# Attention head loop: re-ordered work within a step on the tensor, scalar and vector engines, with a new projection schedule

A Trainium2 kernel in raw Bass, reviewed for correctness before it was run.

## The reference

~~~python
import numpy as np
import jax
import jax.numpy as jnp
def _softmax(x, axis=-1):
    return jax.nn.softmax(x, axis=axis)
def _gelu(x):
    return jax.nn.gelu(x, approximate=True)
def _silu(x):
    return jax.nn.silu(x)
def _sigmoid(x):
    return jax.nn.sigmoid(x)
def _layernorm(x, axis=-1, eps=1e-05):
    m = jnp.mean(x, axis=axis, keepdims=True)
    v = jnp.var(x, axis=axis, keepdims=True)
    return (x - m) / jnp.sqrt(v + eps)
def _scatter_add(tgt, idx, src, axis=0):
    return tgt.at[idx].add(src)
def _segment_sum(src, seg, n):
    return jax.ops.segment_sum(src, seg, n)
kernel_name = 'mk_seq_preln_d2_jaxref_r8_7f4aa4'
def setup_inputs(seed: int=0):
    np.random.seed(seed)
    _w = jnp.asarray
    def _L0_attn_setup():
        import math
        import jax, jax.numpy as jnp
        import numpy as np
        HIDDEN = 128
        NUM_HEADS = 16
        NUM_QUERIES = 2
        NUM_Q_HEADS = NUM_HEADS * NUM_QUERIES
        HEAD_DIM = 64
        Q_DIM = NUM_Q_HEADS * HEAD_DIM
        KV_DIM = NUM_HEADS * HEAD_DIM
        BATCH, SEQ = (4, 128)
        def _alibi_slopes(num_heads: int) -> np.ndarray:
            closest_pow2 = 2 ** int(math.floor(math.log2(num_heads)))
            base = 2.0 ** (-2.0 ** (-(math.log2(closest_pow2) - 3)))
            powers = np.arange(1, closest_pow2 + 1, dtype=np.float32)
            slopes = base ** powers
            if closest_pow2 != num_heads:
                extra_base = 2.0 ** (-2.0 ** (-(math.log2(2 * closest_pow2) - 3)))
                extra_powers = np.arange(1, 2 * (num_heads - closest_pow2) + 1, 2, dtype=np.float32)
                slopes = np.concatenate([slopes, extra_base ** extra_powers])
            return slopes[:num_heads].astype(np.float32)
        ALIBI_SLOPES = jnp.asarray(_alibi_slopes(NUM_Q_HEADS))
        key = jax.random.key(seed)
        k1, k2, k3 = jax.random.split(key, 3)
        inputs = jax.random.normal(k1, (BATCH, SEQ, HIDDEN), dtype=jnp.float32)
        W_qkv = jax.random.normal(k2, (HIDDEN, Q_DIM + 2 * KV_DIM), dtype=jnp.float32) * (1.0 / math.sqrt(HIDDEN))
        W_out = jax.random.normal(k3, (Q_DIM, HIDDEN), dtype=jnp.float32) * (1.0 / math.sqrt(Q_DIM))
        return {'inputs': inputs, 'W_qkv': W_qkv, 'W_out': W_out}
    _L0_attn_in = _L0_attn_setup()
    def _L0_ffn_setup():
        import jax, jax.numpy as jnp
        import numpy as np
        DIM = 128
        HIDDEN = 384
        SCALE = 1.0 / 127.0
        def _dequant(w_int, dtype):
            return w_int.astype(dtype) * jnp.asarray(SCALE, dtype)
        key = jax.random.key(seed)
        k_x, k_g, k_u, k_d = jax.random.split(key, 4)
        x = jax.random.normal(k_x, (4, 256, DIM), dtype=jnp.float32)
        w_gate = jax.random.randint(k_g, (HIDDEN, DIM), -127, 128, dtype=jnp.int32)
        w_up = jax.random.randint(k_u, (HIDDEN, DIM), -127, 128, dtype=jnp.int32)
        w_down = jax.random.randint(k_d, (DIM, HIDDEN), -127, 128, dtype=jnp.int32)
        return {'x': x, 'w_gate': w_gate, 'w_up': w_up, 'w_down': w_down}
    _L0_ffn_in = _L0_ffn_setup()
    def _L1_attn_setup():
        import jax, jax.numpy as jnp
        import numpy as np
        DIM = 128
        HEADS = 16
        HEAD_DIM = 64
        key = jax.random.key(seed)
        ks = jax.random.split(key, 6)
        inner = HEADS * HEAD_DIM
        s = 0.02
        return {'x': jax.random.normal(ks[0], (2, 256, DIM), dtype=jnp.float32), 'Wq': jax.random.normal(ks[1], (DIM, inner), dtype=jnp.float32) * s, 'Wk': jax.random.normal(ks[2], (DIM, inner), dtype=jnp.float32) * s, 'Wv': jax.random.normal(ks[3], (DIM, inner), dtype=jnp.float32) * s, 'Wo': jax.random.normal(ks[4], (inner, DIM), dtype=jnp.float32) * s, 'bo': jax.random.normal(ks[5], (DIM,), dtype=jnp.float32) * s}
    _L1_attn_in = _L1_attn_setup()
    def _L1_ffn_setup():
        import jax, jax.numpy as jnp
        import numpy as np
        CAPACITY_FACTOR = 1.25
        key = jax.random.key(seed)
        ks = jax.random.split(key, 6)
        B, S, H, E = (4, 512, 128, 8)
        scale = 1.0 / np.sqrt(H)
        return {'tokens': jax.random.normal(ks[0], (B, S, H), dtype=jnp.float32), 'gate_w': jax.random.normal(ks[1], (E, H), dtype=jnp.float32) * scale, 'w1': jax.random.normal(ks[2], (E, H, H), dtype=jnp.float32) * scale, 'b1': jax.random.normal(ks[3], (E, H), dtype=jnp.float32) * 0.01, 'w2': jax.random.normal(ks[4], (E, H, H), dtype=jnp.float32) * scale, 'b2': jax.random.normal(ks[5], (E, H), dtype=jnp.float32) * 0.01}
    _L1_ffn_in = _L1_ffn_setup()
    _d = {'L0_attn_inputs': _L0_attn_in['inputs'], 'L0_attn_W_qkv': _L0_attn_in['W_qkv'], 'L0_attn_W_out': _L0_attn_in['W_out'], 'L0_ffn_w_gate': _L0_ffn_in['w_gate'], 'L0_ffn_w_up': _L0_ffn_in['w_up'], 'L0_ffn_w_down': _L0_ffn_in['w_down'], 'L1_attn_Wq': _L1_attn_in['Wq'], 'L1_attn_Wk': _L1_attn_in['Wk'], 'L1_attn_Wv': _L1_attn_in['Wv'], 'L1_attn_Wo': _L1_attn_in['Wo'], 'L1_attn_bo': _L1_attn_in['bo'], 'L1_ffn_gate_w': _L1_ffn_in['gate_w'], 'L1_ffn_w1': _L1_ffn_in['w1'], 'L1_ffn_b1': _L1_ffn_in['b1'], 'L1_ffn_w2': _L1_ffn_in['w2'], 'L1_ffn_b2': _L1_ffn_in['b2']}
    _x0 = _d['L0_attn_inputs']
    _d['L0_attn_inputs'] = jax.random.normal(jax.random.fold_in(jax.random.key(seed), 1), (2, 1024, 128), dtype=_x0.dtype)
    del _x0
    return _d
def reference(L0_attn_inputs, L0_attn_W_qkv, L0_attn_W_out, L0_ffn_w_gate, L0_ffn_w_up, L0_ffn_w_down, L1_attn_Wq, L1_attn_Wk, L1_attn_Wv, L1_attn_Wo, L1_attn_bo, L1_ffn_gate_w, L1_ffn_w1, L1_ffn_b1, L1_ffn_w2, L1_ffn_b2):
    def _L0_attn_ref(inputs, W_qkv, W_out):
        import math
        import jax, jax.numpy as jnp
        import numpy as np
        HIDDEN = 128
        NUM_HEADS = 16
        NUM_QUERIES = 2
        NUM_Q_HEADS = NUM_HEADS * NUM_QUERIES
        HEAD_DIM = 64
        Q_DIM = NUM_Q_HEADS * HEAD_DIM
        KV_DIM = NUM_HEADS * HEAD_DIM
        BATCH, SEQ = (4, 128)
        def _alibi_slopes(num_heads: int) -> np.ndarray:
            closest_pow2 = 2 ** int(math.floor(math.log2(num_heads)))
            base = 2.0 ** (-2.0 ** (-(math.log2(closest_pow2) - 3)))
            powers = np.arange(1, closest_pow2 + 1, dtype=np.float32)
            slopes = base ** powers
            if closest_pow2 != num_heads:
                extra_base = 2.0 ** (-2.0 ** (-(math.log2(2 * closest_pow2) - 3)))
                extra_powers = np.arange(1, 2 * (num_heads - closest_pow2) + 1, 2, dtype=np.float32)
                slopes = np.concatenate([slopes, extra_base ** extra_powers])
            return slopes[:num_heads].astype(np.float32)
        ALIBI_SLOPES = jnp.asarray(_alibi_slopes(NUM_Q_HEADS))
        B, S, _ = inputs.shape
        qkv = inputs @ W_qkv
        q = qkv[..., :Q_DIM].reshape(B, S, NUM_Q_HEADS, HEAD_DIM).transpose(0, 2, 1, 3)
        k = qkv[..., Q_DIM:Q_DIM + KV_DIM].reshape(B, S, NUM_HEADS, HEAD_DIM).transpose(0, 2, 1, 3)
        v = qkv[..., Q_DIM + KV_DIM:].reshape(B, S, NUM_HEADS, HEAD_DIM).transpose(0, 2, 1, 3)
        k = jnp.repeat(k, NUM_QUERIES, axis=1)
        v = jnp.repeat(v, NUM_QUERIES, axis=1)
        pos = jnp.arange(S)
        rel = (pos[None, :] - pos[:, None]).astype(jnp.float32)
        bias = ALIBI_SLOPES[:, None, None] * rel[None, :, :]
        scores = jnp.einsum('bhqd,bhkd->bhqk', q, k) / math.sqrt(HEAD_DIM)
        scores = scores + bias[None]
        causal = pos[:, None] >= pos[None, :]
        scores = jnp.where(causal[None, None], scores, -jnp.inf)
        attn = jax.nn.softmax(scores, axis=-1)
        out = jnp.einsum('bhqk,bhkd->bhqd', attn, v)
        out = out.transpose(0, 2, 1, 3).reshape(B, S, Q_DIM)
        return out @ W_out
    def _L0_ffn_ref(x, w_gate, w_up, w_down):
        import jax, jax.numpy as jnp
        import numpy as np
        DIM = 128
        HIDDEN = 384
        SCALE = 1.0 / 127.0
        def _dequant(w_int, dtype):
            return w_int.astype(dtype) * jnp.asarray(SCALE, dtype)
        wg = _dequant(w_gate, x.dtype)
        wu = _dequant(w_up, x.dtype)
        wd = _dequant(w_down, x.dtype)
        gate = jnp.einsum('bsd,hd->bsh', x, wg)
        up = jnp.einsum('bsd,hd->bsh', x, wu)
        h = jax.nn.silu(gate) * up
        return jnp.einsum('bsh,dh->bsd', h, wd)
    def _L1_attn_ref(x, Wq, Wk, Wv, Wo, bo):
        import jax, jax.numpy as jnp
        import numpy as np
        DIM = 128
        HEADS = 16
        HEAD_DIM = 64
        N, S, _ = x.shape
        scale = 1.0 / np.sqrt(HEAD_DIM).astype(np.float32)
        q = (x @ Wq).reshape(N, S, HEADS, HEAD_DIM).transpose(0, 2, 1, 3)
        k = (x @ Wk).reshape(N, S, HEADS, HEAD_DIM).transpose(0, 2, 1, 3)
        v = (x @ Wv).reshape(N, S, HEADS, HEAD_DIM).transpose(0, 2, 1, 3)
        logits = jnp.einsum('nhid,nhjd->nhij', q, k) * scale
        causal = 1000000000.0 * (jnp.tril(jnp.ones((S, S), dtype=logits.dtype)) - 1.0)
        logits = logits + causal[None, None, :, :]
        attn = jax.nn.softmax(logits, axis=-1)
        out = jnp.einsum('nhij,nhjd->nhid', attn, v)
        out = out.transpose(0, 2, 1, 3).reshape(N, S, HEADS * HEAD_DIM)
        return out @ Wo + bo
    def _L1_ffn_ref(tokens, gate_w, w1, b1, w2, b2):
        import jax, jax.numpy as jnp
        import numpy as np
        CAPACITY_FACTOR = 1.25
        B, S, H = tokens.shape
        E = gate_w.shape[0]
        N = B * S
        cap = int(CAPACITY_FACTOR * N / E)
        x = tokens.reshape(N, H)
        probs = jax.nn.softmax(x @ gate_w.T, axis=-1)
        top2_w, top2_idx = jax.lax.top_k(probs, 2)
        a_e = top2_idx.reshape(-1)
        a_w = top2_w.reshape(-1)
        tok_id = jnp.arange(2 * N) // 2
        counts = jnp.bincount(a_e, length=E)
        keep = counts <= cap
        valid = keep[a_e]
        onehot = jax.nn.one_hot(a_e, E, dtype=jnp.int32)
        pos = jnp.take_along_axis(jnp.cumsum(onehot, axis=0) - 1, a_e[:, None], axis=1)[:, 0]
        p = jnp.where(valid, jnp.minimum(pos, cap - 1), cap)
        x_a = x[tok_id]
        buf = jnp.zeros((E, cap + 1, H), dtype=x.dtype).at[a_e, p].set(x_a)
        h = jax.nn.silu(jnp.einsum('ech,efh->ecf', buf, w1) + b1[:, None, :])
        y = jnp.einsum('ecf,egf->ecg', h, w2) + b2[:, None, :]
        contrib = y[a_e, p] * (a_w * valid.astype(x.dtype))[:, None]
        out = contrib.reshape(N, 2, H).sum(axis=1)
        return out.reshape(B, S, H)
    x = L0_attn_inputs
    x = x + _L0_attn_ref(_layernorm(x, axis=-1), L0_attn_W_qkv, L0_attn_W_out)
    x = x + _L0_ffn_ref(_layernorm(x, axis=-1), L0_ffn_w_gate, L0_ffn_w_up, L0_ffn_w_down)
    x = x + _L1_attn_ref(_layernorm(x, axis=-1), L1_attn_Wq, L1_attn_Wk, L1_attn_Wv, L1_attn_Wo, L1_attn_bo)
    x = x + _L1_ffn_ref(_layernorm(x, axis=-1), L1_ffn_gate_w, L1_ffn_w1, L1_ffn_b1, L1_ffn_w2, L1_ffn_b2)
    return x
_drawn_inputs = setup_inputs
def setup_inputs(seed=0):
    import zlib
    import numpy as np
    out = dict(_drawn_inputs(seed))
    spreads = {}
    factors = {'L1_attn_Wq': 32.754,
     'L1_attn_Wk': 32.809,
     'L1_attn_Wv': 32.09,
     'L1_attn_Wo': 31.902,
     'L1_attn_bo': 64.0}
    for name, (base, spread) in spreads.items():
        noise = np.random.default_rng([zlib.crc32(name.encode()), seed]).standard_normal(out[name].shape)
        drawn = base * np.exp(spread * noise) if base else spread * noise
        out[name] = jnp.asarray(drawn.astype(out[name].dtype))
    for name, factor in factors.items():
        out[name] = (out[name] * factor).astype(out[name].dtype)
    return out
~~~

## The kernel before

This version passed the check below.

Parts that the change does not touch are left out, as marked.

~~~python
import numpy as np
import concourse.bass as bass
from concourse import mybir
from contextlib import ExitStack
F32 = mybir.dt.float32
F32R = mybir.dt.float32r
I32 = mybir.dt.int32
ALU = mybir.AluOpType
ACT = mybir.ActivationFunctionType
AX = mybir.AxisListType
P = 128
C = 128
BATCH = 2
SEQ = 1024
TOK = BATCH * SEQ
NT = TOK // P
QT = SEQ // P
D = 64
KVH = 16
FH = 384
E = 8
SCORE_BANKS = [[0], [1], [0], [2], [0, 1], [1, 2], [0, 1], [1, 2]]
LAG = 3
CAP = int(1.25 * TOK / E)
EPS = 1e-5
MASKED = -1e34
LANES = 4
# ... lines 28 to 30 left out
class Core:
    def __init__(self, nc, ctx):
        self.nc = nc
        def sb(name, shape, dt=F32):
            return ctx.enter_context(nc.sbuf_tensor(name, shape, dt))
        def ps(name, cols):
            return ctx.enter_context(nc.psum_tensor(name, [P, cols], F32))
# ... lines 38 to 43 left out
        self.O = ps("O", 512)
        self.PJ = ps("PJ", 512)
def wait_apart(eng, sem, value, passed):
    wait(eng, sem, value)
    if not isinstance(value, int):
        eng.sem_inc(passed, 1)
def wait(eng, sem, value):
    if isinstance(value, int) and value <= 0:
        return
    eng.wait_ge(sem, value)
class Norm:
    def __init__(self, core, ctx, name, exact):
        nc = core.nc
        self.core, self.exact = core, exact
        def sb(n, shape, dt=F32):
            return ctx.enter_context(nc.sbuf_tensor(f"{name}_{n}", shape, dt))
        def sem(n):
            return ctx.enter_context(nc.semaphore(f"{name}_{n}"))
# ... lines 62 to 81 left out
    STEPS = NT // LANES
    def vector(self, dve, hi=None, lo=None):
# ... lines 84 to 89 left out
        for g in range(self.STEPS + 1):
# ... lines 91 to 93 left out
            if g >= 1:
                s = slice((g - 1) * LANES, g * LANES)
                dve.wait_ge(self.summed, g)
                nc.vector.tensor_scalar(self.neg_mean[:, s], self.sum[:, s], -1.0 / C, None, ALU.mult)\
                    .then_inc(self.mean_ready, 1)
        def var(half):
            s = slice(half * NT // 2, (half + 1) * NT // 2)
            dve.wait_ge(self.squared, (half + 1) * self.STEPS // 2)
            nc.vector.tensor_scalar(self.var[:, s], self.squares[:, s], 1.0 / C, EPS, ALU.mult, ALU.add)\
                .then_inc(self.var_ready, 1)
        def scale(half):
            s = slice(half * NT // 2, (half + 1) * NT // 2)
            dve.wait_ge(self.std_ready, half + 1)
            then(nc.vector.reciprocal(self.rstd[:, s], self.std[:, s]))
            then(nc.vector.tensor_tensor(self.tmp[:, s], self.rstd[:, s], self.rstd[:, s], ALU.mult))
            then(nc.vector.tensor_tensor(self.tmp[:, s], self.tmp[:, s], self.var[:, s], ALU.mult))
            then(nc.vector.tensor_scalar(self.tmp[:, s], self.tmp[:, s], -0.5, 1.5, ALU.mult, ALU.add))
            then(nc.vector.tensor_tensor(self.rstd[:, s], self.rstd[:, s], self.tmp[:, s], ALU.mult))
            if half == 0:
                var(1)
            for t in range(s.start, s.stop):
# ... lines 115 to 123 left out
        var(0)
        for half in range(2):
            scale(half)
            if not self.exact:
                rest(2 * half)
                rest(2 * half + 1)
    def scalar(self, act):
        nc = self.core.nc
        def sqrt(half):
            s = slice(half * NT // 2, (half + 1) * NT // 2)
            act.wait_ge(self.var_ready, half + 1)
            nc.scalar.activation(self.std[:, s], self.var[:, s], ACT.Sqrt).then_inc(self.std_ready, 1)
        for g in range(self.STEPS):
            act.wait_ge(self.mean_ready, g + 1)
            for t in range(g * LANES, (g + 1) * LANES):
                tile = nc.scalar.activation(self.xn[:, t, :], self.core.x[:, t, :], ACT.Square,
                                            bias=self.neg_mean[:, t:t + 1], accum_out=self.squares[:, t:t + 1])
            tile.then_inc(self.squared, 1)
            if g == self.STEPS // 2:
                sqrt(0)
        sqrt(1)
    def round(self, act, hi=None):
        nc = self.core.nc
        for g in range(self.STEPS):
            act.wait_ge(self.turned, g + 1)
            out = self.xT if self.exact else hi
            nc.scalar.activation(out[:, g * 512:(g + 1) * 512], self.core.TP[g % 2][:], ACT.Copy)\
                .then_inc(self.rounded, 1)
    def tensor(self, pe, steps=range(NT // LANES)):
        nc = self.core.nc
        for g in steps:
            pe.wait_ge(self.xn_ready, g + 1)
            if g >= 2:
                pe.wait_ge(self.rounded if self.exact else self.split, g - 1)
            for n in range(LANES):
                last = nc.tensor.transpose(self.core.TP[g % 2][:, n * P:(n + 1) * P],
                                           self.xn[:, g * LANES + n, :], self.core.ident[:])
            last.then_inc(self.turned, 1)
class Attention:
    def __init__(self, core, ctx, name, nq, w_q, w_k, w_out, slopes):
        nc = core.nc
        self.core, self.nq, self.name = core, nq, name
        self.w_q, self.w_k, self.w_out = w_q, w_k, w_out
        self.alibi = slopes is not None
        self.n = 2 * nq * QT
        self.groups = self.n // 4
        self.chunks = 12 * self.n // QT
        self.parts = 1 + nq
        self.proj = 2 * self.parts
        self.when = {2: [2, 4, 6, 10, 12, 15], 1: [1, 3, 5, 6]}[nq]
        self.weights_step = self.when[-1]
        def sb(n, shape, dt=F32):
            return ctx.enter_context(nc.sbuf_tensor(f"{name}_{n}", shape, dt))
        def sem(n):
            return ctx.enter_context(nc.semaphore(f"{name}_{n}"))
        self.xh = sb("xh", [P, TOK], F32R)
        self.xl = sb("xl", [P, TOK], F32R)
        self.V = sb("V", [P, NT, KVH * D])
        if self.alibi:
            self.rel = sb("rel", [P, SEQ])
            self.slopes = sb("slopes", [P, nq * KVH])
            self.slope = sb("slope", [P, nq])
        self.bias = [sb(f"bias{h}", [P, SEQ]) for h in range(nq if self.alibi else 1)]
        self.raw_qk = sb("raw_qk", [P, self.parts, D])
        self.raw_out = sb("raw_out", [P, nq, C])
        self.w_proj = sb("w_proj", [P, self.parts, 2, 2, D], F32R)
        self.w_o = sb("w_o", [P, nq, C])
        self.qk_loaded = sem("qk_loaded")
        self.out_loaded = sem("out_loaded")
        self.w_hi = sem("w_hi")
        self.w_lo = sem("w_lo")
        self.w_o_ready = sem("w_o_ready")
        self.v_hi = sem("v_hi")
        self.v_lo = sem("v_lo")
        self.bias_ready = sem("bias_ready")
        self.slope_ready = sem("slope_ready")
        self.passed = sem("passed")
        self.pool_passed = sem("pool_passed")
        self.pj_done = sem("pj_done")
        self.pj_hi = sem("pj_hi")
        self.pj_lo = sem("pj_lo")
        self.scored = sem("scored")
        self.maxed = sem("maxed")
        self.exped = sem("exped")
        self.turned = sem("turned")
        self.p_hi = sem("p_hi")
        self.p_lo = sem("p_lo")
        self.valued = sem("valued")
        self.o_copied = sem("o_copied")
        self.out_done = sem("out_done")
        self.recip_done = sem("recip_done")
        self.added = sem("added")
    def loop_memory(self, ctx):
        nc, name, nq = self.core.nc, self.name, self.nq
        def sb(n, shape, dt=F32):
            return ctx.enter_context(nc.sbuf_tensor(f"{name}_{n}", shape, dt))
        self.KH = [sb(f"KH{b}", [P, SEQ], F32R) for b in range(2)]
        self.KL = [sb(f"KL{b}", [P, SEQ], F32R) for b in range(2)]
        self.Q = [[sb(f"Q{b}{h}", [P, SEQ], F32R) for h in range(nq)] for b in range(2)]
        self.VS = [sb(f"VS{b}", [P, QT, 2, D], F32R) for b in range(2)]
        self.prob = [sb(f"prob{i}", [P, SEQ]) for i in range(4)]
        self.neg_max = sb("neg_max", [P, 4])
# ... lines 226 to 231 left out
    def place(self, s):
        s %= self.n
        return s // (self.nq * QT), (s // QT) % self.nq, s % QT
    def first_chunk(self, s):
        t = s % QT
        return (s // QT) * 12 + (t if t < 4 else 4 + 2 * (t - 4))
    def score_banks(self, s):
        return SCORE_BANKS[s % QT]
    def score_columns(self, s):
        first = min(self.score_banks(s)) * 512
        return self.core.scores[:, first:first + (s % QT + 1) * P]
    def bank_freed(self, s, bank):
        return max(k for k in range(s - 4, s) if bank in self.score_banks(k)) + 1
    def end_chunk(self, s):
        return self.first_chunk(s) + (1 if s % QT < 4 else 2)
    def at(self, i, per_turn, count):
        return i * per_turn + count
    def projections(self, s, last):
        half = self.n // 2
        phase, k = s // half, s % half
        if s >= self.n or (phase == 1 and last) or k not in self.when:
            return None
        return 1 - phase, self.when.index(k)
    def steps(self, first, last):
        for s in range(self.n + (LAG + 4 if last else 0)):
            def live(k):
                return k < self.n and (k >= 0 or not first)
            yield s, live
    def first_bank(self, m):
        return self.core.scores[:, (m % 3) * 512:(m % 3 + 1) * 512]
# ... lines 262 to 264 left out
    def load(self, sp, j):
# ... lines 266 to 274 left out
        rows = w_out[bass.ds(j * (nq * D), nq * D), :].rearrange("(h d) c -> d h c", d=D)
        for half in range(2):
            sp.dma_start(self.raw_out[half * D:(half + 1) * D, :, :], rows)\
                .then_inc(self.out_loaded, 16)
    def sync(self, sp):
        with sp.Fori(1, KVH) as j:
            self.load(sp, j)
    def pool_w_lo(self, pool, j, before):
# ... lines 283 to 286 left out
        for twice in range(2):
            last = nc.gpsimd.tensor_tensor(self.w_proj[:, :, 1, twice, :], self.raw_qk[:],
                                           self.w_proj[:, :, 0, twice, :].bitcast(F32), ALU.subtract)
        last.then_inc(self.w_lo, 1)
        return self.w_lo, j + 1
    def pool_bias(self, pool, j, h, freed, count, before):
# ... lines 293 to 302 left out
    def gpsimd(self, pool):
        nc, n, nq = self.core.nc, self.n, self.nq
        PJ = 2 * self.proj
        def v_lo(j, b, count, before):
            wait(pool, *before)
            wait(pool, self.v_hi, count)
            nc.gpsimd.tensor_tensor(self.VS[b][:, :, 1, :], self.V[:, b * QT:(b + 1) * QT, bass.ds(j * D, D)],
                                    self.VS[b][:, :, 0, :].bitcast(F32), ALU.subtract).then_inc(self.v_lo, 1)
            return self.v_lo, count
# ... lines 312 to 317 left out
        def project_lo(b, m, event, before):
# ... lines 319 to 328 left out
            return self.pj_lo, event + 1
        def turn(i, last, before):
            for s in range(n):
                if pj := self.projections(s, last):
                    phase = s // (n // 2)
                    before = project_lo(*pj, self.at(i, PJ, self.proj * (1 + phase) + pj[1]), before)
                if s == 1 and nq == 2:
                    before = self.pool_bias(pool, i, 1, self.at(i, n, 0), self.at(i, nq, 2), before)
                if s == 7:
                    before = w_o(i, self.at(i, self.groups, 0), before)
                if s == 6:
                    before = v_lo(i, 1, self.at(i, 2, 2), before)
                if last:
                    continue
                if s == self.weights_step:
                    before = self.pool_w_lo(pool, i + 1, before)
                if s == n // 2 + 6:
                    before = v_lo(i + 1, 0, self.at(i, 2, 3), before)
                if self.alibi and s == n - (nq - 1) * QT + 2:
                    before = self.pool_bias(pool, i + 1, 0, self.at(i, n, n - (nq - 1) * QT), self.at(i, nq, nq + 1), before)
        before = (self.pj_lo, 0)
        for m in range(self.proj):
            before = project_lo(0, m, m, before)
        before = v_lo(0, 0, 1, before)
        turn(0, False, before)
        def end_of_turn(i):
            late_projection = self.when[-1] > 6
            return (self.pj_lo, self.at(i, PJ, self.proj)) if late_projection else (self.v_lo, self.at(i, 2, 1))
        with pool.Fori(1, KVH - 1) as i:
            turn(i, False, end_of_turn(i))
        turn(KVH - 1, True, end_of_turn(KVH - 1))
    def act_w_hi(self, act, j, freed):
        nc = self.core.nc
        wait(act, self.qk_loaded, (j + 1) * 32)
        wait(act, self.pj_done, freed)
        for twice in range(2):
            last = nc.scalar.activation(self.w_proj[:, :, 0, twice, :], self.raw_qk[:], ACT.Copy)
        last.then_inc(self.w_hi, 1)
    def scalar(self, act):
        nc, n, nq = self.core.nc, self.n, self.nq
        G, CH, PJ = self.groups, self.chunks, 2 * self.proj
        def v_hi(j, b, freed):
            wait(act, self.valued, freed)
            nc.scalar.activation(self.VS[b][:, :, 0, :], self.V[:, b * QT:(b + 1) * QT, bass.ds(j * D, D)],
                                 ACT.Copy).then_inc(self.v_hi, 1)
        def project_hi(b, m, event, freed, bank=self.core.PJ):
            part, cols = self.part_of(b, m)
            wait(act, self.pj_done, event + 1)
            wait(act, self.scored, freed)
            out = self.KH[b] if part == 0 else self.Q[b][part - 1]
            nc.scalar.activation(out[:, cols], bank[:], ACT.Copy)
            wait(act, self.pj_lo, event - 1)
            rows = slice(0, P) if part == 0 else slice(D, P)
            nc.scalar.activation(self.pj_copy[m % 2][rows, :], bank[rows, :], ACT.Copy).then_inc(self.pj_hi, 1)
        def round_probs(i, e, c):
            b, h, t = self.place(e)
            g = t // 4
            wait(act, self.turned, self.at(i, CH, c + 1))
            if t % 4 == 0:
                wait(act, self.valued, self.at(i, G, e // 4 - 1))
            k0 = 4 * (c - self.first_chunk(e))
            nk = min(4, t + 1 - k0)
            nc.scalar.activation(self.PH[g][:, k0:k0 + nk, (t % 4) * P:(t % 4 + 1) * P],
                                 self.core.TP[c % 3][:, 0:nk * P].rearrange("p (k q) -> p k q", q=P),
                                 ACT.Copy).then_inc(self.p_hi, 1)
        def turn(i, first, last):
            for s, live in self.steps(first, last):
                if live(s - LAG):
                    round_probs(i, s - LAG, self.first_chunk(s - LAG))
                e = s - 1
                if live(e):
                    b, h, t = self.place(e)
                    nk = (t + 1) * P
                    wait(act, self.maxed, self.at(i, n, e + 1))
                    nc.scalar.activation(self.prob[e % 4][:, 0:nk], self.prob[e % 4][:, 0:nk], ACT.Exp,
                                         bias=self.neg_max[:, e % 4:e % 4 + 1], scale=-1.0,
                                         accum_out=self.row_sum[:, e % 16:e % 16 + 1]).then_inc(self.exped, 1)
                e = s - LAG - 3
                if e % 4 == 3 and live(e):
                    q = e // 4
                    wait(act, self.valued, self.at(i, G, q + 1))
                    wait(act, self.out_done, self.at(i, G, q - 1))
                    nc.scalar.activation(self.o_sb[q % 2][:], self.core.O[:], ACT.Copy).then_inc(self.o_copied, 1)
                if pj := self.projections(s, last):
                    phase = s // (n // 2)
                    project_hi(*pj, self.at(i, PJ, self.proj * (1 + phase) + pj[1]),
                               self.at(i, n, phase * (n // 2)))
                if live(s - LAG):
                    for c in range(self.first_chunk(s - LAG) + 1, self.end_chunk(s - LAG)):
                        round_probs(i, s - LAG, c)
                if s == 6:
                    v_hi(i, 1, self.at(i, G, 0))
                if s == self.weights_step and not last:
                    self.act_w_hi(act, i + 1, self.at(i, PJ, 2 * self.proj))
                if s == n // 2 + 6 and not last:
                    v_hi(i + 1, 0, self.at(i, G, G // 2))
        for m in range(self.proj):
            project_hi(0, m, m, 0, self.first_bank(m))
        v_hi(0, 0, 0)
        turn(0, True, False)
        with act.Fori(1, KVH - 1) as i:
            turn(i, False, False)
        turn(KVH - 1, False, True)
    def vector(self, dve):
        nc, n, nq = self.core.nc, self.n, self.nq
        G, CH, PJ = self.groups, self.chunks, 2 * self.proj
        def rest_of_probs(i, e, c):
            b, h, t = self.place(e)
            g = t // 4
            wait(dve, self.p_hi, self.at(i, CH, c + 1))
            k0 = 4 * (c - self.first_chunk(e))
            nk = min(4, t + 1 - k0)
            cols = slice((t % 4) * P, (t % 4 + 1) * P)
            nc.vector.tensor_tensor(self.PL[g][:, k0:k0 + nk, cols],
                                    self.core.TP[c % 3][:, 0:nk * P].rearrange("p (k q) -> p k q", q=P),
                                    self.PH[g][:, k0:k0 + nk, cols].bitcast(F32), ALU.subtract).then_inc(self.p_lo, 1)
        def turn(i, first, last):
            for s, live in self.steps(first, last):
                if s < n:
                    b, h, t = self.place(s)
                    nk = (t + 1) * P
                    if self.alibi and t == 0 and b == 0:
                        wait(dve, self.bias_ready, self.at(i, nq, h + 1))
                    wait(dve, self.turned, self.at(i, CH, self.end_chunk(s - 4)))
                    wait_apart(dve, self.scored, self.at(i, n, s + 1), self.passed)
                    nc.vector.tensor_tensor_reduce(
                        out=self.prob[s % 4][:, 0:nk], in0=self.score_columns(s),
                        in1=self.bias[h if self.alibi else 0][:, SEQ - nk:SEQ], scale=-1.0 / 8, scalar=3e38,
                        op0=ALU.add, op1=ALU.min, accum_out=self.neg_max[:, s % 4:s % 4 + 1]).then_inc(self.maxed, 1)
                if live(s - LAG):
                    rest_of_probs(i, s - LAG, self.first_chunk(s - LAG))
                e = s - LAG - 4
                if e % 4 == 3 and live(e):
                    q = e // 4
                    b, h, t = self.place(e)
                    r = 4 * (q % 4)
                    wait(dve, self.exped, self.at(i, n, e + 1))
                    nc.vector.reciprocal(self.recip[:, r:r + 4], self.row_sum[:, r:r + 4]).then_inc(self.recip_done, 1)
                    wait(dve, self.recip_done, self.at(i, G, q + 1))
                    wait(dve, self.out_done, self.at(i, G, q + 1))
                    wait(dve, self.added, self.at(i, G, q))
                    for k in range(4):
                        x = self.core.x[:, b * QT + t - 3 + k, :]
                        last_add = nc.vector.scalar_tensor_tensor(
                            out=x, in0=self.core.O[:, k * C:(k + 1) * C], scalar=self.recip[:, r + k:r + k + 1],
                            in1=x, op0=ALU.mult, op1=ALU.add)
                    last_add.then_inc(self.added, 1)
                if live(s - LAG):
                    for c in range(self.first_chunk(s - LAG) + 1, self.end_chunk(s - LAG)):
                        rest_of_probs(i, s - LAG, c)
        turn(0, True, False)
        with dve.Fori(1, KVH - 1) as i:
            turn(i, False, False)
        turn(KVH - 1, False, True)
    def tensor(self, pe):
        nc, n, nq = self.core.nc, self.n, self.nq
        G, CH, PJ = self.groups, self.chunks, 2 * self.proj
        def project(b, m, freed, weights, bank=self.core.PJ):
            part, cols = self.part_of(b, m)
            tok = slice(b * SEQ + cols.start, b * SEQ + cols.stop)
            if m == 0:
                wait(pe, self.w_lo, weights)
            wait(pe, self.pj_hi, freed)
            w = [self.w_proj[:, part, k, :, :].rearrange("c a d -> c (a d)") for k in range(2)]
            nc.tensor.matmul(bank[:], w[0], self.xh[:, tok], start=True, stop=False)
            nc.tensor.matmul(bank[:], w[1], self.xh[:, tok], start=False, stop=False)
            nc.tensor.matmul(bank[:], w[0], self.xl[:, tok], start=False, stop=True)\
                .then_inc(self.pj_done, 1)
        def turn_probs(i, e, c):
            b, h, t = self.place(e)
            wait(pe, self.exped, self.at(i, n, e + 1))
            wait(pe, self.p_lo, self.at(i, CH, c - 2))
            k0 = 4 * (c - self.first_chunk(e))
            for k in range(k0, min(k0 + 4, t + 1)):
                mm = nc.tensor.transpose(self.core.TP[c % 3][:, (k - k0) * P:(k - k0 + 1) * P],
                                         self.prob[e % 4][:, k * P:(k + 1) * P], self.core.ident[:])
            mm.then_inc(self.turned, 1)
        def scores(i, s):
            b, h, t = self.place(s)
            if t == 0:
                wait(pe, self.pj_lo, self.at(i, PJ, self.proj * (1 + b) - 2 * (nq - 1 - h)))
            q = self.Q[b][h][:, t * P:(t + 1) * P]
            for j in sorted(range(len(self.score_banks(s))),
                            key=lambda j: self.bank_freed(s, self.score_banks(s)[j])):
                wait(pe, self.maxed, self.at(i, n, self.bank_freed(s, self.score_banks(s)[j])))
                k0, k1 = j * 512, min((j + 1) * 512, (t + 1) * P)
                out = self.score_columns(s)[:, k0:k1]
                nc.tensor.matmul(out, q, self.KH[b][:, k0:k1], start=True, stop=False)
                mm = nc.tensor.matmul(out, q, self.KL[b][:, k0:k1], start=False, stop=True)
            mm.then_inc(self.scored, 1)
        def values(i, e, first_tile, end_tile):
            b, h, t = self.place(e)
            g, q = t // 4, e // 4
            if first_tile == 0:
                wait(pe, self.p_lo, self.at(i, CH, self.end_chunk(e)))
                wait(pe, self.added, self.at(i, G, q))
                if e % (n // 2) == 3:
                    wait(pe, self.v_lo, self.at(i, 2, 2 * (e // n) + 1 + b))
            for k in range(first_tile, end_tile):
                lo = max(0, k - 4 * g) * P
                v = self.VS[b][:, k, :, :].rearrange("k a d -> k (a d)")
                nc.tensor.matmul(self.core.O[:, lo:512], v, self.PH[g][:, k, lo:512],
                                 start=(k == 0), stop=False)
                mm = nc.tensor.matmul(self.core.O[:, lo:512], v, self.PL[g][:, k, lo:512],
                                      start=False, stop=(k == t))
            if end_tile == t + 1:
                mm.then_inc(self.valued, 1)
        def project_out(i, e):
            b, h, t = self.place(e)
            q = e // 4
            wait(pe, self.o_copied, self.at(i, G, q + 1))
            if e == 3:
                wait(pe, self.w_o_ready, self.at(i, 1, 1))
            for k in range(4):
                mm = nc.tensor.matmul(self.core.O[:, k * C:(k + 1) * C],
                                      self.o_sb[q % 2][:, k * P:(k + 1) * P], self.w_o[:, h, :],
                                      start=True, stop=True)
            mm.then_inc(self.out_done, 1)
        def turn(i, first, last):
            for s, live in self.steps(first, last):
                if live(s - LAG):
                    turn_probs(i, s - LAG, self.first_chunk(s - LAG))
                if first and s == 1:
                    wait(pe, self.pj_hi, self.proj)
                if s < n:
                    scores(i, s)
                e = s - LAG - 4
                if e % 4 == 3 and live(e):
                    project_out(i, e)
                e = s - LAG - 3
                if e % QT == QT - 1 and live(e):
                    values(i, e, QT // 2, QT)
                if pj := self.projections(s, last):
                    phase = s // (n // 2)
                    project(*pj, self.at(i, PJ, self.proj * (1 + phase) + pj[1]), self.at(i, 1, 1 + phase))
                e = s - LAG - 2
                if e % 4 == 3 and live(e):
                    values(i, e, 0, QT // 2)
                if live(s - LAG):
                    for c in range(self.first_chunk(s - LAG) + 1, self.end_chunk(s - LAG)):
                        turn_probs(i, s - LAG, c)
        for m in range(self.proj):
            project(0, m, m - 2, 1, self.first_bank(m))
        turn(0, True, False)
        with pe.Fori(1, KVH - 1) as i:
            turn(i, False, False)
        turn(KVH - 1, False, True)
def attention_layer(core, name, nq, w_q, w_k, w_v, w_out, slopes, x_in=None, bo=None):
    nc = core.nc
    with ExitStack() as ctx:
        att = Attention(core, ctx, name, nq, w_q, w_k, w_out, slopes)
        with ExitStack() as c1:
            norm = Norm(core, c1, name + "_norm", exact=False)
            wv = c1.enter_context(nc.sbuf_tensor(f"{name}_wv", [P, KVH * D], F32))
            wvh = c1.enter_context(nc.sbuf_tensor(f"{name}_wvh", [P, KVH * D], F32R))
            wvl = c1.enter_context(nc.sbuf_tensor(f"{name}_wvl", [P, KVH * D], F32R))
            bo_row = c1.enter_context(nc.sbuf_tensor(f"{name}_bo", [1, C], F32))
            def sem(n):
                return c1.enter_context(nc.semaphore(f"{name}_{n}"))
            x_loaded, wv_loaded, bo_loaded = sem("x_loaded"), sem("wv_loaded"), sem("bo_loaded")
            wv_hi, wv_lo, const_ready, const_step = sem("wv_hi"), sem("wv_lo"), sem("const_ready"), sem("const_step")
            v_done, v_act, v_dve = sem("v_done"), sem("v_act"), sem("v_dve")
            bo_wide = sem("bo_wide")
            block = c1.enter_context(nc.Block())
            @block.sync
            def _(sp):
                if x_in is not None:
                    for g in range(4):
                        sp.dma_start(core.x[:, 4 * g:4 * g + 4, :],
                                     x_in[4 * g * P:4 * (g + 1) * P, :].rearrange("(n p) c -> p n c", p=P))\
                            .then_inc(x_loaded, 16)
                sp.dma_start(wv[:], w_v).then_inc(wv_loaded, 16)
                att.load(sp, 0)
                if bo is not None:
                    sp.dma_start(bo_row[:], bo.rearrange("(a c) -> a c", a=1)).then_inc(bo_loaded, 16)
            @block.gpsimd
            def _(pool):
                if x_in is not None:
                    nc.gpsimd.memset(core.ident[:], 0.0).then_inc(const_step, 1)
                    nc.gpsimd.memset(core.ones_row[:], 1.0).then_inc(const_step, 1)
                    pool.wait_ge(const_step, 2)
                    nc.gpsimd.affine_select(out=core.ident[:], in_=core.ident[:], compare_op=ALU.not_equal,
                                            fill=1.0, base=0, pattern=[[-1, P]], channel_multiplier=1)\
                        .then_inc(const_ready, 1)
                table = att.rel if att.alibi else att.bias[0]
# ... lines 614 to 633 left out
            def _(dve):
# ... lines 635 to 640 left out
                if bo is not None:
                    dve.wait_ge(bo_wide, 1)
                    nc.vector.tensor_tensor(core.x[:], core.x[:],
                                            core.PJ[:, 0:C].unsqueeze(1).broadcast_to([P, NT, C]), ALU.add)
            @block.scalar
            def _(act):
# ... lines 647 to 654 left out
            def _(pe):
# ... lines 656 to 658 left out
                if bo is not None:
                    pe.wait_ge(bo_loaded, 16)
                    nc.tensor.matmul(core.PJ[:, 0:C], core.ones_row[:], bo_row[:], start=True, stop=True)\
                        .then_inc(bo_wide, 1)
                pe.wait_ge(wv_lo, 1)
                for t in range(NT):
# ... lines 665 to 671 left out
                    xh, xl = att.xh[:, t * P:(t + 1) * P], att.xl[:, t * P:(t + 1) * P]
                    for half in range(2):
                        cols = slice(512 * half, 512 * half + 512)
                        out = core.S[t % 2][:, cols]
                        nc.tensor.matmul(out, xh, wvh[:, cols], start=True, stop=False)
# ... lines 677 to 697 left out
def feed_forward(core, w_gate, w_up, w_down):
    nc = core.nc
    NF = FH // P
    SCALE = float(np.float32(1.0 / 127.0))
    with ExitStack() as ctx:
        norm = Norm(core, ctx, "ffn_norm", exact=True)
        def sb(n, shape, dt=F32):
            return ctx.enter_context(nc.sbuf_tensor(f"ffn_{n}", shape, dt))
        def sem(n):
            return ctx.enter_context(nc.semaphore(f"ffn_{n}"))
# ... lines 708 to 794 left out
def mixture(core, gate_w, w1, b1, w2, b2):
    nc = core.nc
    with ExitStack() as ctx:
        norm = Norm(core, ctx, "moe_norm", exact=True)
        def sb(n, shape, dt=F32):
            return ctx.enter_context(nc.sbuf_tensor(f"moe_{n}", shape, dt))
        factor = sb("factor", [P, NT, E])
        any_kept = sb("any_kept", [1, 1], I32)
        with ExitStack() as c1:
            def sb1(n, shape, dt=F32):
                return c1.enter_context(nc.sbuf_tensor(f"gate_{n}", shape, dt))
            def sem(n):
                return c1.enter_context(nc.semaphore(f"gate_{n}"))
# ... lines 808 to 827 left out
            def _(pe):
                pe.wait_ge(loaded, 16)
                nc.tensor.transpose(core.PJ[:, 0:E], gw[:], core.ident[0:E, 0:E]).then_inc(gw_turned, 1)
                norm.tensor(pe)
                pe.wait_ge(gw_copied, 1)
                pe.wait_ge(norm.rounded, norm.STEPS)
                for t in range(NT):
                    mm = nc.tensor.matmul(core.PJ[:, t * E:(t + 1) * E], norm.xT[:, t * P:(t + 1) * P], gwT[:],
                                          start=True, stop=True)
                mm.then_inc(logits_done, 1)
# ... lines 838 to 841 left out
            def _(act):
                norm.scalar(act)
                act.wait_ge(gw_turned, 1)
                nc.scalar.activation(gwT[:], core.PJ[:, 0:E], ACT.Copy).then_inc(gw_copied, 1)
                norm.round(act)
                act.wait_ge(shifted, 1)
                nc.scalar.activation(probs[:], left[:], ACT.Exp).then_inc(exped, 1)
            @block.vector
            def _(dve):
# ... lines 851 to 858 left out
                def by_expert(ap):
                    return ap.unsqueeze(1).broadcast_to([P, NT, E])
                logits = core.PJ[:, 0:NT * E].rearrange("p (n e) -> p n e", e=E)
                dve.wait_ge(logits_done, 1)
                then(nc.vector.reduce_max(most[:], logits, AX.X))
# ... lines 864 to 887 left out
def experts(core, xT, factor, any_kept, w1, b1, w2, b2):
    nc = core.nc
    CH = 4
    with ExitStack() as ctx:
        def sb(n, shape, dt=F32):
            return ctx.enter_context(nc.sbuf_tensor(f"exp_{n}", shape, dt))
        def sem(n):
            return ctx.enter_context(nc.semaphore(f"exp_{n}"))
# ... lines 896 to 900 left out
        upped, silued, downed, added = sem("upped"), sem("silued"), sem("downed"), sem("added")
        out_bank = [core.O, core.PJ]
        block = ctx.enter_context(nc.Block())
        @block.sync
# ... lines 905 to 946 left out
        def _(act):
            kept = act.value_load(any_kept[0:1, 0:1], min_val=0, max_val=1)
            with act.If(kept > 0):
                def expert(e):
                    wait(act, turned, e + 1)
                    wait(act, downed, e * CH)
                    for k in range(2):
                        last = nc.scalar.activation(wT[k][:], core.TP[k][:, 0:P], ACT.Copy)
                    last.then_inc(copied, 1)
                    for c in range(CH):
                        wait(act, upped, e * CH + (c + 1))
# ... lines 958 to 964 left out
        def _(dve):
            kept = dve.value_load(any_kept[0:1, 0:1], min_val=0, max_val=1)
            with dve.If(kept > 0):
                def expert(e):
                    for c in range(CH):
                        wait(dve, downed, e * CH + (c + 1))
                        wait(dve, added, e * CH + c)
                        for k in range(4):
                            t = 4 * c + k
                            last = nc.vector.scalar_tensor_tensor(
                                out=core.x[:, t, :], in0=out_bank[c % 2][:, k * P:(k + 1) * P],
                                scalar=factor[:, t, bass.ds(e, 1)], in1=core.x[:, t, :], op0=ALU.mult, op1=ALU.add)
                        last.then_inc(added, 1)
                expert(0)
                with dve.Fori(1, E) as e:
                    expert(e)
def store(core, out):
    nc = core.nc
    with nc.semaphore("stored") as stored, nc.Block() as block:
# ... lines 984 to 1001 left out
_INS = ['L0_attn_inputs', 'L0_attn_W_qkv', 'L0_attn_W_out', 'L0_ffn_w_gate', 'L0_ffn_w_up', 'L0_ffn_w_down',
        'L1_attn_Wq', 'L1_attn_Wk', 'L1_attn_Wv', 'L1_attn_Wo', 'L1_attn_bo',
        'L1_ffn_gate_w', 'L1_ffn_w1', 'L1_ffn_b1', 'L1_ffn_w2', 'L1_ffn_b2']
def kernel(**inputs):
# ... lines 1006 to 1010 left out
    for name in _INS:
        a = np.ascontiguousarray(inputs[name])
        arrays[name] = a
        aps[name] = nc.dram_tensor(name, a.shape, mybir.dt.from_np(a.dtype), kind="ExternalInput").ap()
    out = nc.dram_tensor("out", (BATCH, SEQ, C), F32, kind="ExternalOutput").ap()
# ... lines 1016 to 1019 left out
~~~

## The change

The change reshuffles each step of the attention pipeline so that engines wait less on one another. Projections for the next half move to earlier steps (`self.when`) and to the front of the step. The value matmuls are split into two halves around the transposes and scores, so the tensor engine has work while the softmax chain catches up. The scalar engine rounds all chunks of a tile together, and the vector engine takes the first chunk of the next tile at the end of its step.

~~~diff
--- before.py
+++ after.py
@@ -169,9 +169,9 @@
         self.groups = self.n // 4
         self.chunks = 12 * self.n // QT
         self.parts = 1 + nq
         self.proj = 2 * self.parts
-        self.when = {2: [2, 4, 6, 10, 12, 15], 1: [1, 3, 5, 6]}[nq]
+        self.when = {2: [0, 3, 5, 8, 11, 13], 1: [0, 2, 3, 5]}[nq]
         self.weights_step = self.when[-1]
         def sb(n, shape, dt=F32):
             return ctx.enter_context(nc.sbuf_tensor(f"{name}_{n}", shape, dt))
         def sem(n):
@@ -392,10 +392,15 @@
                                  self.core.TP[c % 3][:, 0:nk * P].rearrange("p (k q) -> p k q", q=P),
                                  ACT.Copy).then_inc(self.p_hi, 1)
         def turn(i, first, last):
             for s, live in self.steps(first, last):
+                if pj := self.projections(s, last):
+                    phase = s // (n // 2)
+                    project_hi(*pj, self.at(i, PJ, self.proj * (1 + phase) + pj[1]),
+                               self.at(i, n, phase * (n // 2)))
                 if live(s - LAG):
-                    round_probs(i, s - LAG, self.first_chunk(s - LAG))
+                    for c in range(self.first_chunk(s - LAG), self.end_chunk(s - LAG)):
+                        round_probs(i, s - LAG, c)
                 e = s - 1
                 if live(e):
                     b, h, t = self.place(e)
                     nk = (t + 1) * P
@@ -408,15 +413,8 @@
                     q = e // 4
                     wait(act, self.valued, self.at(i, G, q + 1))
                     wait(act, self.out_done, self.at(i, G, q - 1))
                     nc.scalar.activation(self.o_sb[q % 2][:], self.core.O[:], ACT.Copy).then_inc(self.o_copied, 1)
-                if pj := self.projections(s, last):
-                    phase = s // (n // 2)
-                    project_hi(*pj, self.at(i, PJ, self.proj * (1 + phase) + pj[1]),
-                               self.at(i, n, phase * (n // 2)))
-                if live(s - LAG):
-                    for c in range(self.first_chunk(s - LAG) + 1, self.end_chunk(s - LAG)):
-                        round_probs(i, s - LAG, c)
                 if s == 6:
                     v_hi(i, 1, self.at(i, G, 0))
                 if s == self.weights_step and not last:
                     self.act_w_hi(act, i + 1, self.at(i, PJ, 2 * self.proj))
@@ -454,10 +452,8 @@
                     nc.vector.tensor_tensor_reduce(
                         out=self.prob[s % 4][:, 0:nk], in0=self.score_columns(s),
                         in1=self.bias[h if self.alibi else 0][:, SEQ - nk:SEQ], scale=-1.0 / 8, scalar=3e38,
                         op0=ALU.add, op1=ALU.min, accum_out=self.neg_max[:, s % 4:s % 4 + 1]).then_inc(self.maxed, 1)
-                if live(s - LAG):
-                    rest_of_probs(i, s - LAG, self.first_chunk(s - LAG))
                 e = s - LAG - 4
                 if e % 4 == 3 and live(e):
                     q = e // 4
                     b, h, t = self.place(e)
@@ -475,8 +471,10 @@
                     last_add.then_inc(self.added, 1)
                 if live(s - LAG):
                     for c in range(self.first_chunk(s - LAG) + 1, self.end_chunk(s - LAG)):
                         rest_of_probs(i, s - LAG, c)
+                if live(s - LAG + 1):
+                    rest_of_probs(i, s - LAG + 1, self.first_chunk(s - LAG + 1))
         turn(0, True, False)
         with dve.Fori(1, KVH - 1) as i:
             turn(i, False, False)
         turn(KVH - 1, False, True)
@@ -547,27 +545,27 @@
         def turn(i, first, last):
             for s, live in self.steps(first, last):
                 if live(s - LAG):
                     turn_probs(i, s - LAG, self.first_chunk(s - LAG))
+                if pj := self.projections(s, last):
+                    phase = s // (n // 2)
+                    project(*pj, self.at(i, PJ, self.proj * (1 + phase) + pj[1]), self.at(i, 1, 1 + phase))
+                group = s - LAG - 3
+                half = (group % QT + 1) // 2
+                if group % 4 == 3 and live(group):
+                    values(i, group, 0, half)
+                if live(s - LAG):
+                    for c in range(self.first_chunk(s - LAG), self.end_chunk(s - LAG)):
+                        turn_probs(i, s - LAG, c)
                 if first and s == 1:
                     wait(pe, self.pj_hi, self.proj)
                 if s < n:
                     scores(i, s)
+                if group % 4 == 3 and live(group):
+                    values(i, group, half, 2 * half)
                 e = s - LAG - 4
                 if e % 4 == 3 and live(e):
                     project_out(i, e)
-                e = s - LAG - 3
-                if e % QT == QT - 1 and live(e):
-                    values(i, e, QT // 2, QT)
-                if pj := self.projections(s, last):
-                    phase = s // (n // 2)
-                    project(*pj, self.at(i, PJ, self.proj * (1 + phase) + pj[1]), self.at(i, 1, 1 + phase))
-                e = s - LAG - 2
-                if e % 4 == 3 and live(e):
-                    values(i, e, 0, QT // 2)
-                if live(s - LAG):
-                    for c in range(self.first_chunk(s - LAG) + 1, self.end_chunk(s - LAG)):
-                        turn_probs(i, s - LAG, c)
         for m in range(self.proj):
             project(0, m, m - 2, 1, self.first_bank(m))
         turn(0, True, False)
         with pe.Fori(1, KVH - 1) as i:
~~~

## The check

The check is the build for the chip, then a run in the instruction-level simulator with its race detector on. The run must end, and the outputs must be finite and agree with the reference within bounds. The ways it can end:

A. it passes
B. a data race: two accesses to the same memory (SBUF, PSUM or DRAM) that nothing orders, a PSUM bank conflict among them
C. a semaphore race: a wait that different increments can meet, or an increment or clear that is not ordered with a wait and can change what the wait sees
D. deadlock or hang: instructions wait on each other for ever, whether the build finds the cycle, the simulator stops, or the run times out
E. NaN or inf turns up in an output or on the way
F. wrong values: finite, but they differ from the reference by more than the check allows
G. a read of memory that was never written or still holds another tile's data, or an access out of bounds
H. the build refuses the kernel: no space, an operand or instruction that the hardware rules do not allow, or a check of the builder such as low-precision accumulation
I. the chip stops the program with an error

## The review, before the run

**Transposes into TP (highest risk).** `turn_probs` writes `core.TP[c % 3]` and increments `turned` once per call. ACT reads that bank in `round_probs` after `wait(act, self.turned, self.at(i, CH, c + 1))`. DVE reads it in `rest_of_probs` after `p_hi`. PE may reuse the bank after `wait(pe, self.p_lo, self.at(i, CH, c - 2))`, which covers chunk c-3. The scheme needs exactly one `turn_probs` per chunk.

The new PE step keeps `turn_probs(i, s - LAG, self.first_chunk(s - LAG))` at its head. It then adds `for c in range(self.first_chunk(s - LAG), self.end_chunk(s - LAG))`, where the removed loop began at `first_chunk + 1`. The first chunk of every tile is therefore transposed twice. ACT's equivalent merge did drop its separate first call; PE's did not.

Numbers, layer 0, turn 0, s = 3, e = 0, where the chunk range is 0 to 1:
- PE waits `exped >= 1`, writes TP[0], and `turned` becomes 1.
- It then issues the s = 3 projection.
- It writes TP[0] again, and `turned` becomes 2. The second call's only waits are `exped >= 1` and `p_lo >= -2`, which is skipped.
- ACT's read of TP[0] needs only `turned >= 1`. Nothing orders PE's second write against that read, or against DVE's read after `p_hi`. Rewriting the same values does not remove the conflict.

The Trainium skill's PSUM page says a TensorE write and a ScalarE or VectorE access to one bank and quadrant must be kept apart by synchronisation.

The count also drifts. At s = 4 ACT waits `turned >= 2` for chunk 1, already met by the duplicate of chunk 0. ACT may then read TP[1] before its transpose is written. Each layer-0 turn adds 48 + 32 = 80 to `turned`, while `at(i, CH, ...)` assumes 48.

**prob slots.** DVE overwrites `prob[s % 4]` after `turned` and `scored(s)`. PE issues `scores(s)` after both transposes of s-3, so `scored` still protects this slot.

**DVE order.** First chunk of e runs at step e+2, the rest at e+3, then the first chunk of e+1. Chunks stay sequential, including across turns (`first_chunk(-2)` = -4) and in the last turn's tail. `p_lo` receives one increment per chunk.

**Deadlock.** At the end of step s, DVE waits for ACT's rounding at s+1, which needs PE's transposes at s+1.
- Those need `exped` >= s-1, from ACT step s-1, and older `p_lo` counts.
- `scores(s+1)` can need `maxed(s)`, issued by DVE before that wait.
- `values` needs `p_lo` through tile s-6 and an older `added`.
- No cycle appears, and extra `turned` increments only release waits early.

**Value halves.** `half` is 2 for t = 3 and 4 for t = 7, so `2 * half` equals t+1 and `valued` is incremented once per group. `project_out` follows one step later, after `o_copied`.

**Projections.** PE, ACT and Pool all use `projections`. There are six events per phase for `nq` = 2 and four for `nq` = 1. `project_hi` waits `scored` at i*n or i*n + n/2; PE has already issued those scores. `act_w_hi` at step 13 or 5 follows the last phase-0 projection on PE. The `end_of_turn` choice still names Pool's last event: a projection at 29 for `nq` = 2, `v_lo` at 14 for `nq` = 1.

**PH/PL reuse.** ACT's `valued` wait still covers group q-2, and DVE inherits it through `p_hi`.

**Shapes, dtypes, numerics, space.** No operand, allocation or arithmetic changes. TP[2] read early could hold stale bytes, but the TP[0] and TP[1] conflicts come first.

Least trust: the PE `turn`, where the early `turn_probs` call and the full-range loop both cover the first chunk.

A 1%, B 89%, C 4%, D 2%, E 1%, F 1%, G 1%, H 0.5%, I 0.5%.

Forecast: B

## The result

The version failed with a data race.

~~~text
PsumBankConflict: PSUM bank conflict (core 0): Activation READ(TP0) and the earlier PE WRITE(TP0) both use PSUM bank 4, partitions 0-31, and nothing orders them: the earlier instruction is PE instruction #144 and engine Activation is only synchronized with PE instructions through #143. Two engines may not access one 2048-byte PSUM bank within the same 32-partition quadrant at the same time, reads included and whether or not their bytes overlap (here partitions 0-127 on PE and 0-127 on Activation): the bank is one single-ported RAM per partition and the hardware does not arbitrate. On trn2 the NEFF runs to completion and NRT reports TRAINIUM_NC_ERROR_TYPE_PSUM_COLLISION (NRT_EXEC_COMPLETED_WITH_ERR, code 1004), a colliding read can return corrupted data and a colliding Activation or DVE write is mostly dropped; measured for every pairing of a PE write, an Activation read or write and a DVE read or write in one block, clean across quadrants and across banks. Order the two with a semaphore wait, or put them on different banks. (neuron-cc's scheduler fences such pairs, in a pass concourse does not run; Tile serializes the accesses to each PSUM bank.)
Prior Instruction I-2819 :  PE Matmult wait:S[a0_exped]>=1 out=[dt.float32@TP0_set:[[512, 128], [1, 128]]] in=[dt.float32@ident_set:[[128, 128], [1, 128]], dt.float32@a0_prob0_set:[[1024, 128], [1, 128]]] start_tensor_calc=True stop_tensor_calc=True is_transpose=True tile_size=(128, 128) tile_position=(0, 0)  update:S[a0_turned]++1
Current Instruction I-782 : ACT Activation wait:S[a0_turned]>=1 out=[dt.float32r@a0_PH0_set:[[2048, 128], [1, 128]]] in=[dt.float32@TP0_set:[[512, 128], [1, 128]], 0, 1, 0] func=ActivationFunctionType.Copy  update:S[a0_p_hi]++1
~~~

## The repair

A later version passed the same check. Against the failing version:

~~~diff
--- before.py
+++ after.py
@@ -538,20 +538,18 @@
             if e == 3:
                 wait(pe, self.w_o_ready, self.at(i, 1, 1))
             for k in range(4):
                 mm = nc.tensor.matmul(self.core.O[:, k * C:(k + 1) * C],
                                       self.o_sb[q % 2][:, k * P:(k + 1) * P], self.w_o[:, h, :],
                                       start=True, stop=True)
             mm.then_inc(self.out_done, 1)
         def turn(i, first, last):
             for s, live in self.steps(first, last):
-                if live(s - LAG):
-                    turn_probs(i, s - LAG, self.first_chunk(s - LAG))
                 if pj := self.projections(s, last):
                     phase = s // (n // 2)
                     project(*pj, self.at(i, PJ, self.proj * (1 + phase) + pj[1]), self.at(i, 1, 1 + phase))
                 group = s - LAG - 3
                 half = (group % QT + 1) // 2
                 if group % 4 == 3 and live(group):
                     values(i, group, 0, half)
                 if live(s - LAG):
                     for c in range(self.first_chunk(s - LAG), self.end_chunk(s - LAG)):
~~~

## Why

**The fault.** In PE's `turn`, the change kept the old call at the head of the step:

`turn_probs(i, s - LAG, self.first_chunk(s - LAG))`

It also moved the chunk loop up and widened it to start at the first chunk instead of the second:

`for c in range(self.first_chunk(s - LAG), self.end_chunk(s - LAG)):`

Each tile's first chunk is therefore transposed twice into the same `core.TP[c % 3]`, and `mm.then_inc(self.turned, 1)` runs twice. ACT's loop was widened in the same way, but there the separate first call was removed.

**How the message arises.** The ACT instruction in the message waits `turned` >= 1 and reads TP0. In `round_probs`, `self.at(i, CH, c + 1)` is 1 only for turn 0, chunk 0. That is tile e = 0, handled at step s = 3 of the layer with `nq` = 2.

PE at s = 3 then runs as follows:
- One transpose into TP0, since tile 0 has one block. `turned` becomes 1.
- Three projection matmuls, since 3 is in `[0, 3, 5, 8, 11, 13]`. The last one increments `pj_done`.
- No value matmuls, since `group` is -3.
- The same transpose into TP0 again. `turned` becomes 2.

ACT at s = 3 first runs `project_hi`, which waits for that projection's `pj_done`. It then waits `turned` >= 1, which the first transpose already meets. ACT's knowledge of PE thus ends at the last projection matmul, and the next PE instruction is the second transpose.

This fits "only synchronized with PE instructions through #143" with the conflict at #144. The first transpose cannot be the instruction named, because `turned` >= 1 orders it. Lines of the earlier V projection are left out, so the absolute numbers cannot be fully counted.

The second call has no wait that holds it back from a reader. It waits `exped` >= 1, already passed, and `p_lo` >= -2, which `wait` skips.

**The drift.** `turned` also runs ahead of the count its waiters assume. A middle turn has 48 chunks and 32 tiles, so it adds 80 where `at(i, CH, ...)` allows 48. From s = 4 on, a wait on `turned` can be met by an earlier chunk's duplicate. The run stopped before showing any effect of this.

**The repair.** It deletes the two lines of the early call and nothing else. Each chunk is now transposed once, and `turned` again counts chunks.

The reuse chain is whole again. The next write to TP0 is chunk 3, which waits `p_lo` >= 1. DVE gives that increment after its own read, which waited for ACT's `p_hi`. No wait was added or loosened: the unordered write itself is gone, so this is a cure.

The new `self.when`, ACT's order, DVE's moved first chunk and the halved `values` calls all remain in the version that passed. None of them caused the failure.

**Not settled.** No run shows whether the outputs would have been wrong, or which later access the drift would have broken first.

## On a chip

Yes, it can do harm. The Trainium skill's page "PSUM — Partial Sum Buffer" and the tool message both say that a PE write and an ACT or DVE read on one bank and quadrant at once end in error 1004, and that the read can return wrong data. By the code, the surplus `turned` counts could also let ACT read a bank before its transpose is written; how often either overlap would happen in time is not shown.

## The review in hindsight

The review was right, and it named the place that the tool then reported. The deciding step was comparing the new loop's lower bound with the removed one, which "began at `first_chunk + 1`", and then checking the same merge on ACT: "PE's did not." It turned this into a concrete trip, s = 3 and e = 0. There it listed both transposes with the projection between them, and the two waits that fail to hold the second one. The message shows the same TP0 write and the same ACT read at `turned` >= 1.

One small slip: "Each layer-0 turn adds 48 + 32 = 80 to `turned`" holds for the middle turns only. In turn 0 only tiles 0 to 28 are live in `turn_probs`. They hold 42 chunks, so that turn adds 42 + 29 = 71; the last turn handles 35 tiles. The conclusion that the count runs ahead does not change.

## What to carry to other kernels

When a loop's range is widened to take in a case that was handled separately, check on every engine that the separate call is gone. Count the increments per buffer fill: a producer that signals twice for one fill lets later waits on that running count be met before the fill they stand for. Writing the same bytes twice is not harmless, because the second write needs its own ordering against the readers that the first signal released, and in PSUM that ordering is needed per bank and quadrant.
